# A change to a kernel

A Trainium2 kernel in raw Bass. Each change is traced through the code before it is run; then its result is given, and at the end why.

## The inputs

From the reference program:

~~~python
kernel_name = 'mk_gnn_ffn_d1_gnn_r32_2652e0'
~~~

The reference program's inputs, by name, type and shape:

~~~text
x: float32 [50000, 256]
src: int32 [50000]
dst: int32 [50000]
L0_gnn_W1: float32 [256, 256]
L0_gnn_b1: float32 [256]
L0_gnn_W2: float32 [256, 256]
L0_gnn_b2: float32 [256]
L0_ffn_sW1: float32 [256, 256]
L0_ffn_sb1: float32 [256]
L0_ffn_sW2: float32 [256, 128]
L0_ffn_sb2: float32 [128]
L0_ffn_sW3: float32 [128, 256]
L0_ffn_sb3: float32 [256]
L0_ffn_eW1: float32 [4, 256, 128]
L0_ffn_eb1: float32 [4, 128]
L0_ffn_eW2: float32 [4, 128, 64]
L0_ffn_eb2: float32 [4, 64]
L0_ffn_eW3: float32 [4, 64, 256]
L0_ffn_eb3: float32 [4, 256]
L0_ffn_gW: float32 [256, 4]
L0_ffn_gb: float32 [4]
~~~

## The kernel

This version passes the check below. Parts that the changes do not touch are left out, as marked.

~~~python
from contextlib import ExitStack
import numpy as np
import concourse.bass as bass
from concourse import mybir
F32, F32R, F16, I32 = mybir.dt.float32, mybir.dt.float32r, mybir.dt.float16, mybir.dt.int32
ALU = mybir.AluOpType
ACT = mybir.ActivationFunctionType
AX = mybir.AxisListType
P = 128
N = 50000
E = 50000
D = 256
FT = D // P
GN = 500
NG = N // GN
SP_ = 125
NS = GN // SP_
EQ = 5
CAP = EQ * P
NT = NG * EQ
EP = 125
EC = E // EP
CB = 5
BK = 5
STR = BK * CB
# ... lines 26 to 29 left out
LOW = 32
# ... lines 31 to 33 left out
NX = 4
H1T = 6
H2T = 3
NB3 = 14
# ... lines 38 to 40 left out
RND = 12582912.0
def build(nc, x, src, dst, w1t, w2t, b12, wl1, bl1, wl2, bl2, wl3, b3, gw, gb,
          ident, bases16, upper16, iota16, iota, selg, tie, out, agg_x, cnt_x):
    with ExitStack() as ctx:
        def sem(name):
            return ctx.enter_context(nc.semaphore(name))
        def sb(name, shape, dt, c=ctx):
            return c.enter_context(nc.sbuf_tensor(name, shape, dt))
        bank = [ctx.enter_context(nc.psum_tensor(f"bank{b}", [P, 512], F32)) for b in range(8)]
        ident_sb = sb("ident_sb", [P, P], F32)
        iota_sb = sb("iota_sb", [P, GN], F32)
        bias12 = sb("bias12", [P, NS, D], F32)
        bl1_sb = sb("bl1_sb", [P, H1T], F32)
        bl2_sb = sb("bl2_sb", [P, H2T], F32)
        gb_sb = sb("gb_sb", [P, NX], F32)
        tie_sb = sb("tie_sb", [P, NX, NX], F32)
        half_neg = sb("half_neg", [P, EQ], F32)
        ones_r = sb("ones_r", [P, 8], F32R)
        zeros_r = sb("zeros_r", [P, 8], F32R)
# ... lines 60 to 64 left out
        gw_hl = sb("gw_hl", [P, 2, FT, 8], F32R)
        b3_r = sb("b3_r", [NB3, D], F32R)
        selg_r = sb("selg_r", [NB3, 2, P], F32R)
# ... lines 68 to 70 left out
        s_passed = sem("lone_waits_passed")
        def wait_alone(eng, on, value):
            eng.wait_ge(on, value)
            if not isinstance(value, int):
                eng.sem_inc(s_passed, 1)
        s_w = sem("weights_loaded")
# ... lines 77 to 148 stand in the diff
            ones16 = sb("ones16", [EP, EP + 1], F16, c1)
            zero16 = sb("zero16", [EP, GN], F16, c1)
            ei = sb("ei", [EP, 2, EC], I32, c1)
            ef = sb("ef", [EP, 2, EC], F32, c1)
            t0 = sb("t0", [EP, EC], F32, c1)
            t1 = sb("t1", [EP, EC], F32, c1)
            t2 = sb("t2", [EP, EC], F32, c1)
            grp = sb("grp", [EP, EC], F32, c1)
            grp16 = sb("grp16", [EP, EC], F16, c1)
            src_pat = sb("src_pat", [EP, EC], I32, c1)
            src_val = sb("src_val", [EP, EC], F32, c1)
            col16 = sb("col16", [EP, EC], F16, c1)
            rank = sb("rank", [EP, EC], F32, c1)
            slot16 = sb("slot16", [EP, EC], F16, c1)
            tcol = sb("tcol", [EP, EC], F32, c1)
# ... lines 164 to 172 stand in the diff
            s_c0 = sem("sort_constants_loaded")
            s_oh = sem("group_onehots_ready")
            s_one = sem("ones_ready")
            s_tot = sem("stream_totals_ready")
            s_base = sem("stream_bases_ready")
            s_run = sem("running_prefix_ready")
            s_pre = sem("prefix_in_psum")
            s_prod = sem("prefix_selected")
            s_rank = sem("ranks_ready")
            def dve_steps(dve):
                count = [0]
                def step(ins):
                    ins.then_inc(s_c, 1)
                    count[0] += 1
                    dve.wait_ge(s_c, count[0])
                return step
            with nc.Block() as block:
                @block.sync
                def _(sp):
                    sp.dma_start(ei[:, 0], src).then_inc(s_edge_in, 16)
                    sp.dma_start(ei[:, 1], dst).then_inc(s_edge_in, 16)
# ... lines 194 to 199 stand in the diff
                    dve.memset(ones16[:], 1.0).then_inc(s_one, 1)
                    dve.memset(zero16[:], 0.0).then_inc(s_one, 1)
                    dve.memset(base[:, 0], 0.0).then_inc(s_base, 1)
                    dve.wait_ge(s_edge_in, 32)
                    step(dve.tensor_copy(ef[:], ei[:]))
                    step(dve.tensor_scalar(t0[:], ef[:, 0], 1.0 / GN, -0.499, ALU.mult, ALU.add))
                    step(dve.tensor_scalar(grp[:], t0[:], RND, RND, ALU.add, ALU.subtract))
                    step(dve.tensor_copy(grp16[:], grp[:]))
                    dve.wait_ge(s_c0, 48)
                    for k in range(NIT):
                        a = slice(k * STR, (k + 1) * STR)
                        dve.tensor_tensor(
# ... lines 212 to 217 stand in the diff
                    step(dve.tensor_scalar(t2[:], t0[:], RND, RND, ALU.add, ALU.subtract))
                    step(dve.scalar_tensor_tensor(out=t0[:], in0=t2[:], scalar=-float(NS),
                                                  in1=t1[:], op0=ALU.mult, op1=ALU.add))
                    step(dve.tensor_scalar(t1[:], t0[:], float(SP_), 1.0, ALU.mult, ALU.add))
                    step(dve.tensor_tensor(col16[:], t1[:], t2[:], ALU.add))
                    step(dve.tensor_scalar(t0[:], ef[:, 1], HALF_SRC - 0.5, float(NEG_UP),
                                           ALU.is_gt, ALU.mult))
# ... lines 225 to 229 left out
                    for s_ in range(STR):
                        dve.wait_ge(s_tot, s_ // CB + 1)
                        dve.tensor_tensor(
                            base[:, s_ + 1], base[:, s_],
# ... lines 234 to 242 stand in the diff
                                             scalar=-float(LOW), in1=base[LR:EP + 1, 0:STR],
                                             op0=ALU.mult, op1=ALU.add).then_inc(s_run, BK)
                    dve.nop().then_inc(s_prod, BK)
# ... lines 246 to 257 stand in the diff
                            if b:
                                selected(b - 1)
                        selected(BK - 1)
                    dve.wait_ge(s_rank, NIT * BK)
                    step(dve.tensor_reduce(tmax[:, 0:1], base[0:1, STR], AX.X, ALU.max))
                    step(dve.tensor_scalar(tmax[:, 1:2], tmax[:, 0:1], 1.0 / CAP, 0.4995,
                                           ALU.mult, ALU.add))
                    step(dve.tensor_scalar(tmax[:, 2:3], tmax[:, 1:2], RND, RND, ALU.add,
                                           ALU.subtract))
                    step(dve.tensor_copy(rounds_sb[:], tmax[:, 2:3]))
                @block.tensor
                def _(pe):
# ... lines 270 to 278 left out
                    with pe.Fori(0, NIT - 2) as it:
                        pe.wait_ge(s_oh, it + 2)
# ... lines 281 to 286 left out
                    pe.wait_ge(s_base, STR + 2)
                    with pe.Fori(0, NIT) as it:
                        for b in range(BK):
                            n = it * BK + b
                            at = it * STR + b * CB
                            run = run16[:, b * CB:(b + 1) * CB].rearrange("p c g -> p (c g)")
                            o = bank[b][0:EP + 1, 0:CB * NG]
                            pe.wait_ge(s_prod, n + 1)
                            pe.wait_ge(s_run, n + 1)
# ... lines 296 to 303 stand in the diff
                            act.copy(run16[LR:EP + 1, b * CB:(b + 1) * CB]
                                     .rearrange("p c g -> p (c g)"),
                                     bank[b][LR:EP + 1, 0:CB * NG]).then_inc(s_run, 1)
            c_oh.close()
            rows1 = sb("slot_oh", [EP, UNR, CB, P], F16, c1)
            rowsv = sb("slot_val", [EP, UNR, 2, CB, P], F16, c1)
            cols1 = sb("cols1", [EP, UNR, CB, NT], F16, c1)
            tpat = sb("tpat", [P, NT], I32, c1)
            tsrc = sb("tsrc", [P, NT], F32, c1)
            tneg = sb("tneg", [P, NT], F32, c1)
            rank_r = sb("rank_r", [EP, EC], F32, c1)
            class TableSems:
                def __init__(self, tag, ahead):
                    self.ahead = ahead
                    self.step = sem(tag + "table_step")
                    self.row1 = sem(tag + "slot_onehots_ready")
                    self.rowv = sem(tag + "slot_sources_ready")
                    self.rowc = sem(tag + "slot_columns_ready")
                    self.col = sem(tag + "table_onehots_ready")
                    self.added = sem(tag + "table_chunks_added")
                    self.sums = sem(tag + "table_sums_done")
                    self.out = sem(tag + "table_written")
            NB = NTI * UNR
            def table_vector(dve, T, r, rk):
                steps = [0]
                def step(ins):
                    ins.then_inc(T.step, 1)
                    steps[0] += 1
                    if steps[0] < 7:
                        dve.wait_ge(T.step, r * 7 + steps[0])
                    else:
                        wait_alone(dve, T.step, r * 7 + 7)
# ... lines 336 to 346 left out
                with dve.Fori(0, NTI) as it:
                    for u in range(UNR):
                        at = it * (UNR * CB) + u * CB
                        dve.wait_ge(T.added, r * (NB + UNR) + it * UNR + (u + 1))
# ... lines 351 to 375 left out
            def table_pool(pool, T, r):
                with pool.Fori(0, NTI) as it:
                    for u in range(UNR):
                        at = it * (UNR * CB) + u * CB
                        pool.wait_ge(T.row1, r * NB + it * UNR + (u + 1))
                        pool.tensor_tensor(
                            rowsv[:, u, 1], rows1[:, u],
                            col16[:, bass.ds(at, CB)].unsqueeze(2)
                            .to_broadcast([EP, CB, P]), ALU.mult).then_inc(T.rowc, 1)
            def table_scalar(act, T, r):
                with act.Fori(0, NTI) as it:
                    for u in range(UNR):
                        act.wait_ge(T.row1, r * NB + it * UNR + (u + 1))
# ... lines 389 to 414 left out
            with ExitStack() as cx:
# ... lines 416 to 428 left out
                R = {n: sem("more_" + n) for n in
                     "zeros cleared slots gathered stats rstd vector split sums out added".split()}
                with nc.Block() as block:
                    @block.sync
                    def _(sp):
                        rounds = sp.value_load(rounds_sb[0:1, 0:1], min_val=1, max_val=E // CAP + 1)
                        with sp.If(rounds > 1):
                            sp.wait_ge(R["zeros"], 2)
                            with sp.Fori(0, NG) as g:
                                sp.dma_start(agg_x[bass.ds(g, 1)][0],
                                             r_sum[:].rearrange("p f n -> p (f n)"))\
                                  .then_inc(R["cleared"], 16)
                                sp.dma_start(cnt_x[bass.ds(g, 1)][0], r_cnt[:])\
                                  .then_inc(R["cleared"], 16)
                            sp.wait_ge(R["cleared"], 32 * NG)
                    @block.gpsimd
                    def _(pool):
                        rounds = pool.value_load(rounds_sb[0:1, 0:1], min_val=1,
                                                 max_val=E // CAP + 1)
                        with pool.If(rounds > 1):
                            pool.wait_ge(R["cleared"], 32 * NG)
                            with pool.Fori(0, rounds - 1) as r:
                                table_pool(pool, TX, r)
                                wait_alone(pool, TX.out, r * 9 + 10)
                                with pool.Fori(0, NG) as g:
# ... lines 454 to 472 left out
                                    pool.dma_start(agg_x[bass.ds(g, 1)][0],
                                                   r_sum[:].rearrange("p f n -> p (f n)"),
                                                   accum_op=ALU.add).then_inc(R["added"], 16)
                                    pool.dma_start(cnt_x[bass.ds(g, 1)][0], r_cnt[:],
                                                   accum_op=ALU.add).then_inc(R["added"], 16)
                                    wait_alone(pool, R["added"], n * 32 + 32)
                    @block.vector
                    def _(dve):
# ... lines 481 to 486 stand in the diff
                            dve.tensor_copy(rank_r[:], rank[:]).then_inc(R["split"], 1)
                            dve.nop().then_inc(TX.out, 1)
                            dve.wait_ge(R["split"], 2)
                            with dve.Fori(0, rounds - 1) as r:
                                dve.tensor_scalar(rank_r[:], rank_r[:], -float(CAP), None,
                                                  ALU.add).then_inc(R["split"], 1)
                                dve.wait_ge(R["split"], r * (NG + 1) + 3)
# ... lines 494 to 497 left out
                                    def step(ins, k=1):
                                        ins.then_inc(R["vector"], 1)
                                        steps[0] += 1
                                        if k:
                                            dve.wait_ge(R["vector"], n * VS + steps[0])
# ... lines 503 to 535 left out
                    def _(pe):
# ... lines 537 to 559 left out
                    def _(act):
                        rounds = act.value_load(rounds_sb[0:1, 0:1], min_val=1,
                                                max_val=E // CAP + 1)
                        with act.If(rounds > 1):
                            with act.Fori(0, rounds - 1) as r:
                                table_scalar(act, TX, r)
            T0 = TableSems("", 0)
            with nc.Block() as block:
                @block.vector
                def _(dve):
                    table_vector(dve, T0, 0, rank)
                @block.gpsimd
                def _(pool):
                    table_pool(pool, T0, 0)
                @block.scalar
                def _(act):
                    table_scalar(act, T0, 0)
                @block.tensor
                def _(pe):
                    table_tensor(pe, T0, 0)
        with ExitStack() as c2:
# ... lines 581 to 612 left out
            e_mv = sb("e_mv", [P, EQ, 2], F32, c2)
# ... lines 614 to 616 left out
            ln = {}
            for k in (1, 2):
                ln[k] = dict(st=sb(f"l{k}_st", [SP_, NS, 6], F32, c2),
                             mv=sb(f"l{k}_mv", [SP_, NS, 2], F32, c2),
# ... lines 621 to 637 left out
            s_more = sem("more_sums_loaded")
            s_agf = sem("all_sums_ready")
            x_v = x.rearrange("(g p s) d -> g p s d", p=SP_, s=NS)
            out_v = out.rearrange("(g p s) d -> g p s d", p=SP_, s=NS)
            s_x = [sem(f"x_loaded{h}") for h in range(2)]
            s_rows = [sem(f"rows_gathered{h}") for h in range(2)]
            s_store = [sem(f"out_stored{h}") for h in range(2)]
# ... lines 645 to 653 left out
            S = {n: sem(n) for n in names}
            class G:
                def __init__(self, k, c):
                    self.k, self.c = k, c
                    self.h = c % 2
                def __add__(self, d):
                    return G(self.k, self.c + d)
                def at(self):
                    return self.k * 2 + self.c
                def n(self, per, done=0):
                    return self.k * (2 * per) + (self.c * per + done)
                def dma(self, per):
                    return self.k * per + (self.c // 2 + 1) * per
            def layernorm_pool(pool, g, k, mv, tag, per):
                n = mv.shape[1]
                pn = mv.shape[0]
                wait_alone(pool, S[f"{tag}_mv_ready"], g.n(per, per))
                L = ln[k] if k else dict(var=e_var, rstd=e_rstd)
                pool.tensor_scalar(L["var"][:], mv[:, :, 1], EPS, None,
                                   ALU.add).then_inc(S[f"{tag}_var_ready"], 1)
                pool.wait_ge(S[f"{tag}_var_ready"], g.n(1, 1))
                if tag == "e":
                    pool.wait_ge(S["e_norm_ready"], g.n(EQ))
                elif tag == "l1":
                    pool.wait_ge(S["xn_ready"], g.n(NS))
                else:
                    pool.wait_ge(S["x1n_ready"], g.n(NS))
                pool.tensor_tensor(L["rstd"][:], L["var"][:], half_neg[0:pn, 0:n],
                                   ALU.pow).then_inc(S[f"{tag}_rstd_ready"], 1)
            def gather(pool, g):
                pool.wait_ge(S["e_lo_ready"], g.n(1, -1)) if g.c >= 2 else None
                if g.c >= 2:
                    pool.wait_ge(s_rows[g.h], (g + -2).dma(16 * EQ))
                pool.tensor_copy(slots[g.h][:], src_of_slot[:, bass.ds(g.at() * EQ, EQ)])\
                    .then_inc(S["slots_copied"], 1)
                wait_alone(pool, S["slots_copied"], g.n(1, 1))
                for q in range(EQ):
                    pool.indirect_dma_start(
                        out=rows[g.h][:, q, :], out_offset=None, in_=x,
                        in_offset=bass.IndirectOffsetOnAxis(ap=slots[g.h][:, q:q + 1], axis=0),
                        bounds_check=N - 1, oob_is_err=False).then_inc(s_rows[g.h], 16)
            def edges_vector_a(dve, g):
                dve.wait_ge(s_rows[g.h], g.dma(16 * EQ))
                dve.wait_ge(S["e_var_ready"], g.n(1)) if g.c else None
                for q in range(EQ):
                    dve.bn_stats(e_st[:, q, :], rows[g.h][:, q, :]).then_inc(S["e_st_ready"], 1)
                wait_alone(dve, S["e_st_ready"], g.n(EQ, EQ))
                for q in range(EQ):
                    dve.bn_aggr(e_mv[:, q, :], e_st[:, q, :]).then_inc(S["e_mv_ready"], 1)
            def edges_vector_nb(dve, g):
                dve.wait_ge(S["e_rstd_ready"], g.n(1, 1))
# ... lines 705 to 711 stand in the diff
                    .then_inc(S["cols_copied"], 1)
                if g.c:
                    wait_alone(pool, S["agg_done"], g.n(3))
                wait_alone(pool, S["cols_copied"], g.n(1, 1))
# ... lines 716 to 722 stand in the diff
                                   ALU.add).then_inc(S["oh_sum_ready"], 1)
                pool.wait_ge(S["oh_sum_ready"], g.n(3, 1))
                pool.tensor_tensor(oh_four[:], oh_pair[:, 0], oh_pair[:, 1],
                                   ALU.add).then_inc(S["oh_sum_ready"], 1)
                pool.wait_ge(S["oh_sum_ready"], g.n(3, 2))
                if g.c:
                    pool.wait_ge(S["agg_done"], g.n(3))
                pool.tensor_tensor(oh_sum[:], e_oh[:, 4].bitcast(F32), oh_four[:],
                                   ALU.add).then_inc(S["oh_sum_ready"], 1)
            def edges_vector_lo(dve, g):
                dve.wait_ge(S["e_hi_ready"], g.n(1, 1))
                dve.tensor_tensor(e_lo[:], rows[g.h][:], e_hi[:].bitcast(F32),
                                  ALU.subtract).then_inc(S["e_lo_ready"], 1)
# ... lines 736 to 741 left out
            def edges_scalar_hi(act, g):
# ... lines 743 to 745 left out
                act.copy(e_hi[:], rows[g.h][:]).then_inc(S["e_hi_ready"], 1)
# ... lines 747 to 759 left out
            def ln1_vector_a(dve, g):
                dve.wait_ge(s_x[g.h], g.dma(16))
                if g.c:
                    dve.wait_ge(S["l1_var_ready"], g.n(1))
                for s in range(NS):
                    dve.bn_stats(ln[1]["st"][:, s, :], x_sb[g.h][:, s, :])\
                       .then_inc(S["l1_st_ready"], 1)
                wait_alone(dve, S["l1_st_ready"], g.n(NS, NS))
                for s in range(NS):
                    dve.bn_aggr(ln[1]["mv"][:, s, :], ln[1]["st"][:, s, :])\
                       .then_inc(S["l1_mv_ready"], 1)
            def ln1_vector_nb(dve, g):
                dve.wait_ge(S["l1_rstd_ready"], g.n(1, 1))
                dve.scalar_tensor_tensor(out=ln[1]["nb"][:], in0=ln[1]["mv"][:, :, 0], scalar=-1.0,
                                         in1=ln[1]["rstd"][:], op0=ALU.mult,
                                         op1=ALU.mult).then_inc(S["l1_nb_ready"], 1)
            def ln1_scalar(act, g):
                act.wait_ge(S["l1_nb_ready"], g.n(1, 1))
                act.wait_ge(S["xT_done"], g.n(2)) if g.c else None
                for s in range(NS):
                    act.activation(xn_sb[:, s, :], x_sb[g.h][:, s, :], ACT.Identity,
                                   bias=ln[1]["nb"][:, s:s + 1],
                                   scale=ln[1]["rstd"][:, s:s + 1]).then_inc(S["xn_ready"], 1)
# ... lines 783 to 788 left out
            def to_hi(act, dst, g, f, b, done, ready):
                act.wait_ge(S[done], g.n(2 if done != "agg_done" else 3, f + 1))
                act.copy(dst[:, f, :], bank[b][:, 0:GN]).then_inc(S[ready], 1)
            def to_lo(dve, dst, hi, g, f, b, hi_ready, ready):
                dve.wait_ge(S[hi_ready], g.n(2, f + 1))
                dve.tensor_tensor(dst[:, f, :], bank[b][:, 0:GN], hi[:, f, :].bitcast(F32),
                                  ALU.subtract).then_inc(S[ready], 1)
# ... lines 796 to 918 left out
            def step_scalar(act, i, more, front, back, prep):
                g, p = i + 1, i + 2
                def ag_high(f):
                    if f == 0 and g.c:
                        act.wait_ge(S["gnn_done"], g.n(2))
                    if more:
                        act.wait_ge(s_agf, g.n(FT, f + 1))
                        act.copy(ag_hi[:, f, :], agf_sb[:, f, :]).then_inc(S["agg_hi_ready"], 1)
# ... lines 927 to 935 left out
                if back:
                    act.wait_ge(S["lg_done"], i.n(1, 1))
                    act.copy(lgT_sb[:], bank[7][0:8, 0:GN]).then_inc(S["lgT_ready"], 1)
# ... lines 939 to 941 left out
                def h1_value(t):
# ... lines 943 to 947 left out
                    act.activation(h1f[t % NF1][:], bank[L1_BANKS[t]][:, 0:GN], ACT.Relu,
                                   bias=bl1_sb[:, t:t + 1]).then_inc(S["h1_relu_ready"], 1)
                def h1_high(t):
# ... lines 951 to 953 left out
                    act.copy(h1_hi[:, t, :], h1f[t % NF1][:]).then_inc(S["h1_hi_ready"], 1)
                if back:
# ... lines 956 to 967 left out
                    act.copy(wT_r[:], bank[6][0:NB3, 0:GN]).then_inc(S["wT_ready"], 1)
                if prep:
                    edges_scalar_norm(act, p)
                if back:
                    def h2_value(t):
# ... lines 973 to 975 left out
                        act.activation(h2f[t][:], bank[t % 2][:, 0:GN], ACT.Relu,
                                       bias=bl2_sb[:, t:t + 1]).then_inc(S["h2_relu_ready"], 1)
                    def h2_high(t):
# ... lines 979 to 984 left out
                        act.copy(h2_hi[:, t, :], h2f[t][:]).then_inc(S["h2_hi_ready"], 1)
# ... lines 986 to 994 left out
            def gates_vector(dve, i):
                own = [0]
                NGS = 13
                def step(ins):
                    ins.then_inc(S["gates_own"], 1)
                    own[0] += 1
                    dve.wait_ge(S["gates_own"], i.n(NGS, own[0]))
# ... lines 1002 to 1010 left out
                dve.tensor_tensor(z[:], z[:], g1[:].unsqueeze(2).to_broadcast(b4),
                                  ALU.subtract).then_inc(S["gate_step"], 1)
# ... lines 1013 to 1017 left out
                dve.tensor_tensor(gd[:], ga[:], r, ALU.subtract).then_inc(S["gate_step"], 1)
# ... lines 1019 to 1035 left out
                dve.tensor_tensor(wst[:, :, NX:2 * NX], gd[:], wst[:, :, 0:NX],
                                  ALU.subtract).then_inc(S["gates_ready"], 1)
                assert own[0] + 1 == NGS
            def graph_vector(dve, g, j):
# ... lines 1040 to 1045 left out
                for s in (2 * j, 2 * j + 1):
                    dve.scalar_tensor_tensor(
# ... lines 1048 to 1050 left out
                        op0=ALU.mult, op1=ALU.add).then_inc(S["x1_ready"], 1)
# ... lines 1052 to 1057 left out
            def step_vector(dve, i, more, front, back, prep):
                g, p = i + 1, i + 2
                def ag_low(f):
                    if more:
                        dve.wait_ge(S["agg_hi_ready"], g.n(2, f + 1))
                        dve.tensor_tensor(ag_lo[:, f, :], agf_sb[:, f, :],
                                          ag_hi[:, f, :].bitcast(F32),
                                          ALU.subtract).then_inc(S["agg_lo_ready"], 1)
                    else:
                        to_lo(dve, ag_lo, ag_hi, g, f, 4 + f, "agg_hi_ready", "agg_lo_ready")
                def add_more(f):
                    dve.wait_ge(s_more, g.n(32, 32))
# ... lines 1070 to 1077 stand in the diff
                    ag_low(0)
# ... lines 1079 to 1084 stand in the diff
                        dve.wait_ge(S["agg_done"], g.n(3, 3))
                        dve.tensor_tensor(cnt_sb[:], bank[6][0:SP_, 0:NS], more_cnt[:],
                                          ALU.add).then_inc(S["cnt_ready"], 1)
                    ag_low(1)
                    for f in range(FT):
# ... lines 1090 to 1097 left out
                def h1_low(t):
                    dve.wait_ge(S["h1_hi_ready"], i.n(H1T, t + 1))
                    dve.tensor_tensor(h1_lo[:, t, :], h1f[t % NF1][:],
                                      h1_hi[:, t, :].bitcast(F32),
                                      ALU.subtract).then_inc(S["h1_lo_ready"], 1)
                if back:
# ... lines 1104 to 1109 stand in the diff
                if prep:
                    ln1_vector_a(dve, p)
                if front:
# ... lines 1113 to 1120 stand in the diff
                    dve.tensor_tensor(h2f[t][:], h2f[t][:], bank[6 + t][:, 0:GN],
                                      ALU.mult).then_inc(S["h2_gated"], 1)
                def h2_low(t):
                    dve.wait_ge(S["h2_hi_ready"], i.n(H2T, t + 1))
                    dve.tensor_tensor(h2_lo[:, t, :], h2f[t][:], h2_hi[:, t, :].bitcast(F32),
                                      ALU.subtract).then_inc(S["h2_lo_ready"], 1)
                if back:
                    gated(0)
                if front:
                    if g.c:
                        dve.wait_ge(S["l2_var_ready"], g.n(1))
                    graph_stats(dve, g, 0)
                if back:
# ... lines 1134 to 1139 stand in the diff
                    graph_stats(dve, g, 1)
                    for s in range(NS):
                        wait_alone(dve, S["l2_st_ready"], g.n(NS, s + 1))
                        dve.bn_aggr(L["mv"][:, s, :], L["st"][:, s, :])\
# ... lines 1144 to 1149 stand in the diff
                        dve.wait_ge(S["x1T_done"], g.n(2))
                    for s in range(NS):
                        dve.tensor_scalar(x1n_sb[:, s, :], x1_sb[g.h][:, s, :],
                                          L["mv"][:, s, 0:1], L["rstd"][:, s:s + 1],
                                          ALU.subtract, ALU.mult).then_inc(S["x1n_ready"], 1)
                if back:
# ... lines 1156 to 1170 left out
            def load_more(sp, g):
                if g.c:
                    sp.wait_ge(s_agf, g.n(FT))
# ... lines 1174 to 1180 left out
            def step_sync(sp, i, more, back, load):
                if load:
                    load_x(sp, i + 3)
                if more and (not isinstance(i.k, int) or i.c + 2 < NG):
                    load_more(sp, i + 2)
                if back:
                    sp.wait_ge(S["out_ready"], i.n(2, 2))
# ... lines 1188 to 1204 stand in the diff
                run(eng, G(0, 1))
                run(eng, G(0, 2))
                with eng.Fori(0, (NG - 6) // 2) as k:
                    run(eng, G(k, 3))
                    run(eng, G(k, 4))
                for c in range(NG - 3, NG):
                    run(eng, G(0, c))
# ... lines 1212 to 1222 left out
            with nc.Block() as block:
                @block.sync
                def _(sp):
                    def program(more):
                        load_x(sp, G(0, 0))
                        load_x(sp, G(0, 1))
                        if more:
                            load_more(sp, G(0, 0))
                        def run(e, i):
                            f = flags(i)
                            step_sync(e, i, more, f["back"], f["load"])
                        steps(run, sp)
                        for h in range(2):
                            sp.wait_ge(s_store[h], 16 * (NG // 2))
# ... lines 1237 to 1249 stand in the diff
                        step_pool(e, i, f["front"], f["prep"], f["load"])
# ... lines 1251 to 1256 stand in the diff
                    dve.memset(one16[:], 1.0).then_inc(S["rows_cleared"], 1)
# ... lines 1258 to 1267 stand in the diff
                            step_vector(e, i, more, f["front"], f["back"], f["prep"])
                        steps(run, dve)
# ... lines 1270 to 1275 stand in the diff
                        ln1_scalar(act, G(0, 0))
                        def run(e, i):
                            f = flags(i)
                            step_scalar(e, i, more, f["front"], f["back"], f["prep"])
                        steps(run, act)
# ... lines 1281 to 1286 stand in the diff
                        step_tensor(e, i, f["front"], f["back"])
                    steps(run, pe)
def _rows(a):
    return np.ascontiguousarray(a)
def kernel(**inputs):
# ... lines 1292 to 1301 left out
    l2 = np.stack([np.concatenate([e2[e], half] if e % 2 == 0 else [half, e2[e]], axis=1)
# ... lines 1303 to 1306 left out
    b3 = np.concatenate([v[f + "eb3"]] * 3 + [v[f + "sb3"][None]] * 2, axis=0)
    selg = np.zeros((NB3, 3, P), np.float32)
# ... lines 1309 to 1314 left out
    tie = np.zeros((P, NX, NX), np.float32)
# ... lines 1316 to 1320 left out
    named = {
# ... lines 1322 to 1325 left out
        "gw": tiles(v[f + "gW"]), "gb": v[f + "gb"],
# ... lines 1327 to 1330 left out
        "iota": np.tile(np.arange(1, GN + 1), (P, 1)).astype(np.float32),
# ... lines 1332 to 1345 left out
~~~

## The check

Each version is built for the chip and then run in the instruction-level simulator with its race detector on. The run must end, and the outputs must be finite and agree with the reference within bounds. A version can fail by a data race, a semaphore race, a deadlock, NaN or inf, wrong values, a read of memory that it has not written, or a refusal by the build. The simulator fills memory that was never written with NaN and refuses most reads of bytes that still belong to an earlier tile.

## Change 1, to the kernel above

~~~diff
--- before.py
+++ after.py
@@ -77,72 +77,22 @@
         s_cst = sem("constants_loaded")
         s_edge_in = sem("edges_loaded")
         s_bs = sem("bias_ready")
-        with ExitStack() as c0:
+        with ExitStack() as c1:
             stage = {}
             parts = (("w1", w1t, w1_hl, 1), ("w2", w2t, w2_hl, 1), ("wl1", wl1, wl1_hl, 1),
                      ("wl2", wl2, wl2_hl, 1), ("wl3", wl3, wl3_hl, 1))
             for nm, ap, hl, _ in parts:
-                stage[nm] = sb("st_" + nm, [P, *hl.shape[2:]], F32, c0)
-            st_gw = sb("st_gw", [P, FT, NX], F32, c0)
-            st_b3 = sb("st_b3", [NB3, D], F32, c0)
-            st_b3b = sb("st_b3b", [NB3, D], F32, c0)
-            st_sel = sb("st_sel", [NB3, 3, P], F32, c0)
-            st_b = sb("st_b", [P, 2, D], F32, c0)
-            b3_hi = sb("b3_hi", [NB3, D], F32R, c0)
-            b3_lo = sb("b3_lo", [NB3, D], F32, c0)
+                stage[nm] = sb("st_" + nm, [P, *hl.shape[2:]], F32, c1)
+            st_gw = sb("st_gw", [P, FT, NX], F32, c1)
+            st_b3 = sb("st_b3", [NB3, D], F32, c1)
+            st_b3b = sb("st_b3b", [NB3, D], F32, c1)
+            st_sel = sb("st_sel", [NB3, 3, P], F32, c1)
+            st_b = sb("st_b", [P, 2, D], F32, c1)
+            b3_hi = sb("b3_hi", [NB3, D], F32R, c1)
+            b3_lo = sb("b3_lo", [NB3, D], F32, c1)
             s_hi = sem("weight_high_ready")
+            s_small = sem("small_weight_step")
             s_lo = sem("weight_low_ready")
-            with nc.Block() as block:
-                @block.sync
-                def _(sp):
-                    for nm, ap, _, _ in parts:
-                        sp.dma_start(stage[nm][:], ap).then_inc(s_w, 16)
-                    sp.dma_start(st_gw[:], gw).then_inc(s_w, 16)
-                    sp.dma_start(st_b3[:], b3).then_inc(s_w, 16)
-                    sp.dma_start(st_sel[:], selg).then_inc(s_w, 16)
-                    sp.dma_start(st_b[:], b12.partition_broadcast(P)).then_inc(s_w, 16)
-                    sp.dma_start(ident_sb[:], ident).then_inc(s_cst, 16)
-                    sp.dma_start(iota_sb[:], iota).then_inc(s_cst, 16)
-                    sp.dma_start(bl1_sb[:], bl1).then_inc(s_cst, 16)
-                    sp.dma_start(bl2_sb[:], bl2).then_inc(s_cst, 16)
-                    sp.dma_start(gb_sb[:], gb.partition_broadcast(P)).then_inc(s_cst, 16)
-                    sp.dma_start(tie_sb[:], tie).then_inc(s_cst, 16)
-                @block.vector
-                def _(dve):
-                    dve.wait_ge(s_w, 16 * 9)
-                    n = 0
-                    for nm, _, hl, _ in parts:
-                        dve.tensor_copy(hl[:, 0], stage[nm][:]).then_inc(s_hi, 1)
-                        n += 1
-                        dve.wait_ge(s_hi, n)
-                        dve.tensor_tensor(hl[:, 1], stage[nm][:], hl[:, 0].bitcast(F32),
-                                          ALU.subtract).then_inc(s_lo, 1)
-                    dve.tensor_copy(gw_hl[:, 0, :, 0:NX], st_gw[:]).then_inc(s_hi, 1)
-                    dve.tensor_copy(gw_hl[:, 1, :, 0:NX], st_gw[:]).then_inc(s_hi, 1)
-                    dve.memset(gw_hl[:, 1, :, NX:8].bitcast(F32), 0.0).then_inc(s_lo, 1)
-                    dve.wait_ge(s_hi, n + 2)
-                    dve.tensor_tensor(gw_hl[:, 0, :, NX:8], st_gw[:],
-                                      gw_hl[:, 0, :, 0:NX].bitcast(F32),
-                                      ALU.subtract).then_inc(s_lo, 1)
-                    dve.tensor_copy(b3_hi[:], st_b3[:]).then_inc(s_hi, 1)
-                    dve.wait_ge(s_hi, n + 3)
-                    dve.tensor_tensor(b3_lo[:], st_b3[:], b3_hi[:].bitcast(F32),
-                                      ALU.subtract).then_inc(s_hi, 1)
-                    dve.wait_ge(s_hi, n + 4)
-                    dve.tensor_scalar(st_b3b[:], b3_lo[:], st_sel[:, 2, 1:2], None,
-                                      ALU.mult).then_inc(s_hi, 1)
-                    dve.wait_ge(s_hi, n + 5)
-                    dve.scalar_tensor_tensor(out=b3_r[:], in0=b3_hi[:].bitcast(F32),
-                                             scalar=st_sel[:, 2, 0:1], in1=st_b3b[:],
-                                             op0=ALU.mult, op1=ALU.add).then_inc(s_lo, 1)
-                    dve.tensor_copy(selg_r[:], st_sel[:, 0:2]).then_inc(s_lo, 1)
-                    for s in range(NS):
-                        dve.tensor_tensor(bias12[:, s], st_b[:, 0], st_b[:, 1],
-                                          ALU.add).then_inc(s_bs, 1)
-                    dve.memset(half_neg[:], -0.5).then_inc(s_bs, 1)
-                    dve.memset(ones_r[:].bitcast(F32), 1.0).then_inc(s_bs, 1)
-                    dve.memset(zeros_r[:].bitcast(F32), 0.0).then_inc(s_bs, 1)
-        with ExitStack() as c1:
             up16 = sb("up16", [EP, EP + 1], F16, c1)
             base16 = sb("base16", [EP + 1, EP + 1], F16, c1)
             io16 = sb("io16", [P, GN], F16, c1)
@@ -164,9 +114,8 @@
             tmax = sb("tmax", [1, 4], F32, c1)
             c_oh = ExitStack()
             oh = sb("oh", [EP, EC, NG], F16, c_oh)
-            prod = sb("prod", [EP, BK, CB, NG], F32, c_oh)
+            prod = sb("prod", [EP + 1, BK, CB, NG], F32, c_oh)
             base = sb("base", [EP + 1, STR + 1, NG], F32, c_oh)
-            base_t = sb("base_t", [EP + 1, STR, NG], F32, c_oh)
             base_hi = sb("base_hi", [EP + 1, STR, NG], F16, c_oh)
             run16 = sb("run16", [EP + 1, STR, NG], F16, c_oh)
             s_c = sem("sort_step")
@@ -194,6 +143,18 @@
                     sp.dma_start(io16[:], iota16).then_inc(s_c0, 16)
                     sp.dma_start(up16[:], upper16).then_inc(s_c0, 16)
                     sp.dma_start(base16[:], bases16).then_inc(s_c0, 16)
+                    for nm, ap, _, _ in parts:
+                        sp.dma_start(stage[nm][:], ap).then_inc(s_w, 16)
+                    sp.dma_start(st_gw[:], gw).then_inc(s_w, 16)
+                    sp.dma_start(st_b3[:], b3).then_inc(s_w, 16)
+                    sp.dma_start(st_sel[:], selg).then_inc(s_w, 16)
+                    sp.dma_start(st_b[:], b12.partition_broadcast(P)).then_inc(s_w, 16)
+                    sp.dma_start(ident_sb[:], ident).then_inc(s_cst, 16)
+                    sp.dma_start(iota_sb[:], iota).then_inc(s_cst, 16)
+                    sp.dma_start(bl1_sb[:], bl1).then_inc(s_cst, 16)
+                    sp.dma_start(bl2_sb[:], bl2).then_inc(s_cst, 16)
+                    sp.dma_start(gb_sb[:], gb.partition_broadcast(P)).then_inc(s_cst, 16)
+                    sp.dma_start(tie_sb[:], tie).then_inc(s_cst, 16)
                 @block.vector
                 def _(dve):
                     step = dve_steps(dve)
@@ -212,6 +173,29 @@
                             oh[:, a], grp16[:, a].unsqueeze(2).to_broadcast([EP, STR, NG]),
                             io16[0:EP, 0:NG].unsqueeze(1).to_broadcast([EP, STR, NG]),
                             ALU.is_equal).then_inc(s_oh, 1)
+                    dve.wait_ge(s_w, 16 * 9)
+                    dve.tensor_copy(gw_hl[:, 0, :, 0:NX], st_gw[:]).then_inc(s_small, 1)
+                    dve.tensor_copy(gw_hl[:, 1, :, 0:NX], st_gw[:]).then_inc(s_small, 1)
+                    dve.memset(gw_hl[:, 1, :, NX:8].bitcast(F32), 0.0).then_inc(s_lo, 1)
+                    dve.wait_ge(s_small, 2)
+                    dve.tensor_tensor(gw_hl[:, 0, :, NX:8], st_gw[:],
+                                      gw_hl[:, 0, :, 0:NX].bitcast(F32),
+                                      ALU.subtract).then_inc(s_lo, 1)
+                    dve.tensor_copy(b3_hi[:], st_b3[:]).then_inc(s_small, 1)
+                    dve.wait_ge(s_small, 3)
+                    dve.tensor_tensor(b3_lo[:], st_b3[:], b3_hi[:].bitcast(F32),
+                                      ALU.subtract).then_inc(s_small, 1)
+                    dve.wait_ge(s_small, 4)
+                    dve.tensor_scalar(st_b3b[:], b3_lo[:], st_sel[:, 2, 1:2], None,
+                                      ALU.mult).then_inc(s_small, 1)
+                    dve.wait_ge(s_small, 5)
+                    dve.scalar_tensor_tensor(out=b3_r[:], in0=b3_hi[:].bitcast(F32),
+                                             scalar=st_sel[:, 2, 0:1], in1=st_b3b[:],
+                                             op0=ALU.mult, op1=ALU.add).then_inc(s_lo, 1)
+                    dve.tensor_copy(selg_r[:], st_sel[:, 0:2]).then_inc(s_lo, 1)
+                    dve.memset(half_neg[:], -0.5).then_inc(s_bs, 1)
+                    dve.memset(ones_r[:].bitcast(F32), 1.0).then_inc(s_bs, 1)
+                    dve.memset(zeros_r[:].bitcast(F32), 0.0).then_inc(s_bs, 1)
                     step(dve.scalar_tensor_tensor(out=t1[:], in0=grp[:], scalar=-float(GN),
                                                   in1=ef[:, 0], op0=ALU.mult, op1=ALU.add))
                     step(dve.tensor_scalar(t0[:], t1[:], 1.0 / NS, -0.375, ALU.mult, ALU.add))
@@ -234,9 +218,10 @@
                             bank[s_ // CB][0:EP + 1, (s_ % CB) * NG:(s_ % CB + 1) * NG],
                             ALU.add).then_inc(s_base, 1)
                         dve.wait_ge(s_base, s_ + 2)
-                    step(dve.tensor_scalar(base_t[:], base[:, 0:STR], 1.0 / LOW, -0.49,
+                    base_t = prod[:].rearrange("p b c g -> p (b c) g")
+                    step(dve.tensor_scalar(base_t, base[:, 0:STR], 1.0 / LOW, -0.49,
                                            ALU.mult, ALU.add))
-                    step(dve.tensor_scalar(base_hi[:], base_t[:], RND, RND, ALU.add,
+                    step(dve.tensor_scalar(base_hi[:], base_t, RND, RND, ALU.add,
                                            ALU.subtract))
                     dve.tensor_copy(run16[0:LR], base_hi[0:LR]).then_inc(s_base, 1)
                     dve.scalar_tensor_tensor(out=run16[LR:EP + 1], in0=base_hi[LR:EP + 1],
@@ -246,12 +231,12 @@
                     with dve.Fori(0, NIT) as it:
                         def selected(b):
                             dve.wait_ge(s_prod, it * BK + (BK + b + 1))
-                            dve.tensor_reduce(rank[:, bass.ds(it * STR + b * CB, CB)], prod[:, b],
+                            dve.tensor_reduce(rank[:, bass.ds(it * STR + b * CB, CB)], prod[0:EP, b],
                                               AX.X, ALU.add).then_inc(s_rank, 1)
                         for b in range(BK):
                             dve.wait_ge(s_run, it * BK + (BK + b + 1))
                             dve.tensor_tensor(
-                                prod[:, b],
+                                prod[0:EP, b],
                                 bank[b][0:EP, 0:CB * NG].rearrange("p (c g) -> p c g", c=CB),
                                 oh[:, bass.ds(it * STR + b * CB, CB)], ALU.mult)\
                                .then_inc(s_prod, 1)
@@ -296,8 +281,21 @@
                             pe.matmul(o, base16[:], run, start=True, stop=False)
                             pe.matmul(o, up16[:], onehots(at), start=False,
                                       stop=True).then_inc(s_pre, 1)
+                @block.gpsimd
+                def _(pool):
+                    for n, (nm, _, hl, _) in enumerate(parts):
+                        pool.wait_ge(s_hi, n + 1)
+                        pool.tensor_tensor(hl[:, 1], stage[nm][:], hl[:, 0].bitcast(F32),
+                                           ALU.subtract).then_inc(s_lo, 1)
+                    pool.wait_ge(s_w, 16 * 9)
+                    for s in range(NS):
+                        pool.tensor_tensor(bias12[:, s], st_b[:, 0], st_b[:, 1],
+                                           ALU.add).then_inc(s_bs, 1)
                 @block.scalar
                 def _(act):
+                    act.wait_ge(s_w, 16 * 9)
+                    for nm, _, hl, _ in parts:
+                        act.copy(hl[:, 0], stage[nm][:]).then_inc(s_hi, 1)
                     with act.Fori(0, NIT) as it:
                         for b in range(BK):
                             act.wait_ge(s_pre, it * BK + (b + 1))
@@ -481,6 +479,7 @@
                         rounds = dve.value_load(rounds_sb[0:1, 0:1], min_val=1,
                                                 max_val=E // CAP + 1)
                         with dve.If(rounds > 1):
+                            dve.wait_ge(s_cst, 16 * 6)
                             dve.memset(r_sum[:], 0.0).then_inc(R["zeros"], 1)
                             dve.memset(r_cnt[:], 0.0).then_inc(R["zeros"], 1)
                             dve.memset(r_rows[:], 0.0).then_inc(R["split"], 1)
@@ -705,7 +704,7 @@
                 dve.scalar_tensor_tensor(out=e_nb[:], in0=e_mv[:, :, 0], scalar=-1.0,
                                          in1=e_rstd[:], op0=ALU.mult,
                                          op1=ALU.mult).then_inc(S["e_nb_ready"], 1)
-            def edges_pool_oh(pool, g):
+            def edges_onehots(pool, g):
                 if g.c:
                     pool.wait_ge(S["e_oh_ready"], g.n(EQ))
                 pool.tensor_copy(cols[:], col_of_slot[:, bass.ds(g.at() * EQ, EQ)])\
@@ -716,7 +715,7 @@
                 for q in range(EQ):
                     pool.tensor_scalar(e_oh[:, q, :], iota_sb[:], cols[:, q:q + 1], None,
                                        ALU.is_equal).then_inc(S["e_oh_ready"], 1)
-            def edges_pool_sum(pool, g):
+            def edges_sum(pool, g):
                 pool.wait_ge(S["e_oh_ready"], g.n(EQ, EQ))
                 pool.tensor_tensor(oh_pair[:], e_oh[:, 0:2].bitcast(F32),
                                    e_oh[:, 2:4].bitcast(F32),
@@ -1070,8 +1069,6 @@
                     dve.wait_ge(S["agg_done"], g.n(3, f + 1))
                     dve.tensor_tensor(agf_sb[:, f, :], bank[4 + f][:, 0:GN],
                                       more_sb[:, f, :], ALU.add).then_inc(s_agf, 1)
-                if prep:
-                    edges_vector_a(dve, p)
                 if front:
                     if more:
                         add_more(0)
@@ -1079,6 +1076,8 @@
                 if back:
                     for f in range(FT):
                         to_lo(dve, x1T_lo, x1T_hi, i, f, f, "x1T_hi_ready", "x1T_lo_ready")
+                if prep:
+                    edges_vector_a(dve, p)
                 if front:
                     if more:
                         add_more(1)
@@ -1104,6 +1103,8 @@
                     gates_vector(dve, i)
                 if prep:
                     edges_vector_nb(dve, p)
+                if not back:
+                    edges_onehots(dve, p)
                 if back:
                     for t in range(H1T):
                         h1_low(t)
@@ -1113,8 +1114,6 @@
                     dve.wait_ge(S["xb_ready"], g.n(1, 1))
                     dve.wait_ge(S["inv_ready"], g.n(1, 1))
                     graph_vector(dve, g, 0)
-                if prep:
-                    ln1_vector_nb(dve, p)
                 def gated(t):
                     dve.wait_ge(S["gate_bc_done"], i.n(2, t + 1))
                     dve.wait_ge(S["h2_relu_ready"], i.n(H2T, t + 1))
@@ -1134,6 +1133,8 @@
                     gated(1)
                     for t in range(H2T):
                         h2_low(t)
+                if prep:
+                    ln1_vector_nb(dve, p)
                 if front:
                     L = ln[2]
                     graph_vector(dve, g, 1)
@@ -1144,6 +1145,8 @@
                            .then_inc(S["l2_mv_ready"], 1)
                 if prep:
                     edges_vector_lo(dve, p)
+                if not back:
+                    edges_sum(dve, p)
                 if front:
                     dve.wait_ge(S["l2_rstd_ready"], g.n(1, 1))
                     if g.c:
@@ -1188,17 +1191,18 @@
                     sp.dma_start(out_v[bass.ds(i.at(), 1)][0] if not isinstance(i.k, int)
                                  else out_v[i.at()], out_sb[i.h][:]).then_inc(s_store[i.h], 16)
             def step_pool(pool, i, front, prep, load):
-                if prep:
-                    layernorm_pool(pool, i + 2, 0, e_mv, "e", EQ)
-                    edges_pool_oh(pool, i + 2)
                 if load:
                     gather(pool, i + 3)
                 if prep:
+                    layernorm_pool(pool, i + 2, 0, e_mv, "e", EQ)
+                    if i.c >= 0:
+                        edges_onehots(pool, i + 2)
+                        edges_sum(pool, i + 2)
                     layernorm_pool(pool, i + 2, 1, ln[1]["mv"], "l1", NS)
-                    edges_pool_sum(pool, i + 2)
+                if front:
+                    layernorm_pool(pool, i + 1, 2, ln[2]["mv"], "l2", NS)
+                if prep:
                     xb_pool(pool, i + 2)
-                if front:
-                    layernorm_pool(pool, i + 1, 2, ln[2]["mv"], "l2", NS)
             def steps(run, eng):
                 run(eng, G(0, -1))
                 run(eng, G(0, 0))
@@ -1237,13 +1241,13 @@
                     either(sp, program)
                 @block.gpsimd
                 def _(pool):
+                    pool.wait_ge(s_cst, 16 * 6)
+                    pool.wait_ge(S["rows_cleared"], 1)
+                    gather(pool, G(0, 0))
                     pool.wait_ge(S["rows_cleared"], 2)
-                    gather(pool, G(0, 0))
                     gather(pool, G(0, 1))
                     layernorm_pool(pool, G(0, 0), 0, e_mv, "e", EQ)
                     layernorm_pool(pool, G(0, 0), 1, ln[1]["mv"], "l1", NS)
-                    edges_pool_oh(pool, G(0, 0))
-                    edges_pool_sum(pool, G(0, 0))
                     xb_pool(pool, G(0, 0))
                     def run(e, i):
                         f = flags(i)
@@ -1251,6 +1255,7 @@
                     steps(run, pool)
                 @block.vector
                 def _(dve):
+                    dve.wait_ge(s_cst, 16 * 6)
                     for h in range(2):
                         dve.memset(rows[h][:], 0.0).then_inc(S["rows_cleared"], 1)
                     dve.memset(wst[:], 1.0).then_inc(S["rows_cleared"], 1)
@@ -1258,10 +1263,12 @@
                     dve.wait_ge(S["rows_cleared"], 4)
                     def program(more):
                         p = G(0, 0)
+                        ln1_vector_a(dve, p)
+                        edges_onehots(dve, p)
                         edges_vector_a(dve, p)
-                        ln1_vector_a(dve, p)
                         edges_vector_nb(dve, p)
                         ln1_vector_nb(dve, p)
+                        edges_sum(dve, p)
                         edges_vector_lo(dve, p)
                         def run(e, i):
                             f = flags(i)
@@ -1270,6 +1277,7 @@
                     either(dve, program)
                 @block.scalar
                 def _(act):
+                    act.wait_ge(s_cst, 16 * 6)
                     def program(more):
                         edges_scalar_norm(act, G(0, 0))
                         edges_scalar_hi(act, G(0, 0))
@@ -1281,6 +1289,7 @@
                     either(act, program)
                 @block.tensor
                 def _(pe):
+                    pe.wait_ge(s_cst, 16 * 6)
                     pe.wait_ge(S["rows_cleared"], 4)
                     def run(e, i):
                         f = flags(i)
~~~

### Trace

1. Hunks in order.
- H1: the `c0` block goes. `stage`, `st_*`, `b3_hi` and `b3_lo` move to `c1`; new `s_small`.
- H2: `prod` grows to `EP + 1` partitions; `base_t` is dropped.
- H3: nine `s_w` DMAs and six `s_cst` DMAs move behind the `s_c0` loads.
- H4: small-weight DVE work moves into the sort block (`s_w`, `s_small`, `s_lo`, `s_bs`).
- H5: `base_t` becomes a view of `prod`.
- H6: `prod[0:EP, b]` in the loop.
- H7: new gpsimd block writes `hl[:, 1]` and `bias12`; ScalarE writes `hl[:, 0]` (`s_hi`).
- H8: `s_cst` wait in the extra-round DVE branch.
- H9, H10: renames to `edges_onehots` and `edges_sum`.
- H11, H12: `edges_vector_a` moves later.
- H13, H16: `edges_onehots(dve, p)` and `edges_sum(dve, p)` under `if not back`.
- H14, H15: `ln1_vector_nb` moves later.
- H17: `step_pool` is reordered, with an `i.c >= 0` guard.
- H18 to H22: `s_cst` waits on four engines, a split `rows_cleared` wait, and group 0's one-hots and sum move to DVE.

2. Space. Per partition: `oh` 400×100×2 = 80,000 B; `prod` 10,000; `base` 10,400; `base_hi` and `run16` 5,000 each; `ei` and `ef` 6,400; the per-edge arrays about 15,200. `base_t` returns 10,000. The `stage` tiles now live beside `oh`. Their shapes come from lines 60 to 64, which are left out, so no total can be formed. The author's removal of `base_t` suggests tight space, and the question stays unresolved.

3. Weight split. Nine DMAs give `s_w` = 144. ScalarE waits for 144 and copies five times, so `s_hi` runs 1..5 from one FIFO engine. Pool part n waits `s_hi >= n + 1` before it reads `hl[:, 0]` and `stage`, and that wait carries the DMA order through ScalarE. `pool.wait_ge(s_w, 144)` covers `st_b`. All operands are in SBUF, so GpSimd touches no PSUM. The float32r writes are engine writes, not casting DMAs; ScalarE's `e_hi` copy has the same form. DVE's `s_small` counts: 2 after the two `gw_hl` copies, 3 after `b3_hi`, 4 after `b3_lo`, 5 after `st_b3b`. Each read waits on its producer's count. Only DVE increments `s_small`, so it does not mix with `s_hi`.

4. Waits lost with `c0`. The old block never waited on `s_cst`. The new 96 waits come before reads of `iota_sb`, `ident_sb` and the biases in the last block and in the extra round. `s_lo` and `s_bs` have no printed waits. Their consumers lie in later blocks, in the same relation to their producers as `rank` across the block edge.

5. `base_t` alias. `prod` as [126, 25, 100] matches `base[:, 0:STR]`, shape [126, 25, 100]. The first `step` writes all 126 partitions and waits. The second reads it and waits on `s_c`. So the read has finished before the loop's first write of `prod[0:EP, 0]`. The shapes 125×5×100 match `bank[b][0:EP]` and `oh`. Partition 125 is not read afterwards.

6. Which steps have `not back`? `flags` (lines 1212 to 1222) is left out. `back` works on group i, and `steps` runs c = −1..99, so i = −1 is the one step without a group, matching the Pool guard `i.c >= 0`. DVE therefore makes the one-hots for groups 0 and 1, and Pool makes them for groups 2..99.

7. Counts. `cols_copied` gets one increment per group, `e_oh_ready` five and `oh_sum_ready` three.
- Group 0 on DVE: `cols_copied` 1, `e_oh_ready` 5, `oh_sum_ready` 3.
- Group 1 on DVE: waits `e_oh_ready >= 5` and `agg_done >= 3`, then reaches 2, 10 and 6.
- Group 2 on Pool: waits `e_oh_ready >= 10` before overwriting `cols`, and `agg_done >= 6` before writing `e_oh`.
- Group 99: waits 495 and 297.

Can increments from two engines meet one wait? Pool's `cols_copied` increment follows `e_oh_ready >= 10`, after DVE's second copy. Pool's `oh_sum_ready` increments follow `agg_done >= 6`. That implies group 1's aggregation, whose third increment is the count matmul behind `oh_sum` (its wait is in left-out lines). Pool's `e_oh` and `oh_pair` writes for group 2 sit behind that same 6, so the handover is ordered.

8. DVE neighbours for group 1. `oh_pair` of group 0 was read before `oh_sum_ready >= 2`, which DVE itself waited on. `oh_four` was read by the write of `oh_sum`(0), which precedes `agg_done` 3, and DVE waits on that in `edges_onehots`. `e_oh[:, 4]` is closed by the same wait. Does `agg_done >= 3` deadlock at step −1? The front part already waits `agg_done >= g.n(3, 3)` = 3 earlier in that step, and group 0's one-hots and sum come from the prologue. All two-input operands start at partition 0.

9. Prologue order. DVE runs `ln1_vector_a`, one-hots, `edges_vector_a`, then `edges_vector_nb`. Pool runs the two gathers, layernorm "e", then "l1". Layernorm "e" needs `e_mv_ready` 5, which DVE gives after `s_rows[0]` = 80, with no circular wait. `rows_cleared >= 1` can only be DVE's first memset, `rows[0]`, because VectorE's queue is strict FIFO; `>= 2` covers `rows[1]`.

10. `gather` first in `step_pool`. At step −1, `gather(2)` waits `e_lo_ready >= g.n(1, -1)` = 1, from the prologue's `edges_vector_lo(0)`, and `s_rows[0] >= 80`. At step i it needs `e_lo`(i+1), issued by DVE in step i−1. Before that point DVE needs Pool's `e_rstd` and `l1_rstd`(i+1), both in Pool's step i−1. It also needs `xb_ready`(i), from step i−2. `l2_rstd` is waited on after `edges_vector_lo`. DVE's `bn_stats` read of `rows[h]` precedes `e_lo` in the FIFO.

11. `xb_pool` after "l2". Pool's l2(i+1) needs `l2_mv` from DVE step i. That step needs `xb_ready`(i+1), issued at the end of Pool step i−1. The body of `xb_pool` is left out.

12. Later `ln1_vector_nb`. It needs `l1_rstd`(i+2), which comes behind Pool's `agg_done` of group i+1 and `xn_ready` of i+1. DVE already waits for that whole aggregation, `agg_done >= g.n(3, 3)`, in the front part of step i, so it comes first. ScalarE's `ln1_scalar(p)` now depends on DVE passing `h2_low`, which needs `h2_high`. A cycle arises only if ScalarE issues `ln1_scalar` before `h2_high`. No such call is printed before `h2_high`, and lines 986 to 994, after it, are left out. `mv` is overwritten next by `bn_aggr` in step i+1, many DVE operations later, behind the `l1_st_ready` wait.

13. Later `edges_vector_a`. It now follows the `x1T` lows, which depend on ScalarE and TensorE work that precedes `edges_scalar_norm`. `e_var_ready >= p` still guards `e_mv`, and `edges_vector_nb` follows it.

14. Weighing. No printed line gives a certain fault. Open possibilities, in the order they would be met: SBUF space in `c1` at build, then an ordering that depends on hidden `flags` or ScalarE order. The riskiest new access is Pool's group-2 write of `cols` and `e_oh` after DVE's group-1 use. It is closed by `pool.wait_ge(S["e_oh_ready"], g.n(EQ))` and `wait_alone(pool, S["agg_done"], g.n(3))`. The forecast is a pass.

Verdict before the run: it passes the check (chance of passing: 62 in 100).

### Result

The version passed the check.

## Why change 1 passed

A near version failed with a data race:

~~~text
RaceCondition: Single-core race (core 0)
READ(iota_sb) without proper synchronization with prior op WRITE(iota_sb) that updates constants_loaded to 32, but this READ only waited on constants_loaded >= 0. The prior op is SDMA packets on HWDGE queue of SP (qSPDynamicHW) engines 0,1,2,3,4,5,6,7,8,9,10,11,12,13,14,15 (#15 on engine 0).
Prior Instruction I-67 :  SP DMACopy out=[dt.float32@iota_sb_set:[[500, 128], [1, 500]]] in=[dt.float32@in_iota_set:[[500, 128], [1, 500]]] queue=qSPDynamicHW mode=Copy oob_is_err=True cce_op=AluOpType.bypass single_packet=False ant_dge_precooked=True  update:S[constants_loaded]+=16
[cut]
~~~

From that version to this one:

~~~diff
--- before.py
+++ after.py
@@ -480,4 +480,5 @@
                                                 max_val=E // CAP + 1)
                         with dve.If(rounds > 1):
+                            dve.wait_ge(s_cst, 16 * 6)
                             dve.memset(r_sum[:], 0.0).then_inc(R["zeros"], 1)
                             dve.memset(r_cnt[:], 0.0).then_inc(R["zeros"], 1)
@@ -1241,4 +1242,5 @@
                 @block.gpsimd
                 def _(pool):
+                    pool.wait_ge(s_cst, 16 * 6)
                     pool.wait_ge(S["rows_cleared"], 1)
                     gather(pool, G(0, 0))
@@ -1254,4 +1256,5 @@
                 @block.vector
                 def _(dve):
+                    dve.wait_ge(s_cst, 16 * 6)
                     for h in range(2):
                         dve.memset(rows[h][:], 0.0).then_inc(S["rows_cleared"], 1)
@@ -1275,4 +1278,5 @@
                 @block.scalar
                 def _(act):
+                    act.wait_ge(s_cst, 16 * 6)
                     def program(more):
                         edges_scalar_norm(act, G(0, 0))
@@ -1286,4 +1290,5 @@
                 @block.tensor
                 def _(pe):
+                    pe.wait_ge(s_cst, 16 * 6)
                     pe.wait_ge(S["rows_cleared"], 4)
                     def run(e, i):
~~~

The weakest place was the six constant loads that the change moves into the sort block: `ident_sb`, `iota_sb`, `bl1_sb`, `bl2_sb`, `gb_sb` and `tie_sb`, each `.then_inc(s_cst, 16)`, 96 in all. Group 0's one-hots read `iota_sb[:]` in `edges_onehots(dve, p)`, now near the start of DVE's last block.

The rule comes from the message: a read of DMA-written bytes must be ordered after that DMA, here by a wait on its semaphore. The near version's read "only waited on constants_loaded >= 0". I-67 is `sp.dma_start(iota_sb[:], iota)`, the second `s_cst` load, hence 32. The reader is cut; likely it is the `is_equal` in `edges_onehots`.

The near version lacked the five `wait_ge(s_cst, 16 * 6)` lines: the extra-round DVE branch, and Pool, DVE, ScalarE and TensorE in the last block. The Trainium skill, DMA: Bandwidth & Descriptors, states that only a DMA's full increment shows its data landed, and that DMAs sharing a semaphore can fill each other's count. So 96 is the safe value; a wait for the message's 32 would not be.

The original kernel has these loads with no printed `s_cst` wait. What ordered them there is not printed; likely SP's later `s_edge_in` and `s_c0` loads, issued behind them and waited on. The change puts them last among SP's loads in the sort block. On the chip: not run.

The trace in hindsight. Step 4 decided it: the new waits for 96 precede the reads of `iota_sb` and the other constants, and the near version's race shows that the reader of `iota_sb` needs one. Steps 4 and 14 each hold a false sentence. Step 14 ranked Pool's group-2 handover as the riskiest access, while the observed failure lay on `s_cst`. Steps 2, 6, 7, 11 and 12 rested on left-out lines: the `stage` shapes, `flags`, the count matmul's wait, `xb_pool` and ScalarE's order. Step 4 closed `s_lo` and `s_bs` by analogy with `rank`, and the analogy is false: DVE writes `rank`, waits `s_rank` for `NIT * BK` in the sort block and reads it itself, while ScalarE and Pool write `hl` and Pool writes `bias12` with no printed wait on `s_lo` or `s_bs`. The pass settles SBUF space in `c1`, and, for the simulator run only, the one-hot handover and the absence of a cycle around `ln1_vector_nb`.

To carry over. When a change moves DMA loads to another block or to the end of a queue, check that every engine reading those tiles is still ordered after the loads, for example by a wait on their semaphore, or on an increment that carries that wait, as Pool is here with `s_hi`. With several DMAs in flight at once on one semaphore, the wait must be for their full total.
